# A change to a kernel

A Trainium2 kernel in raw Bass. Each change is traced through the code before it is run; then its result is given, and at the end why.

## The inputs

From the reference program:

~~~python
kernel_name = 'mk_macaron_d1_jaxref_r8_1e8380'
~~~

The reference program's inputs, by name, type and shape:

~~~text
L0_attn_x: float32 [32, 256, 128]
L0_attn_in_w1: float32 [512, 128]
L0_attn_conv_w1: float32 [256, 1, 4]
L0_attn_conv_b1: float32 [256]
L0_attn_xp_w1: float32 [40, 256]
L0_attn_dtp_w1: float32 [256, 8]
L0_attn_dtp_b1: float32 [256]
L0_attn_A_log1: float32 [256, 16]
L0_attn_Dvec1: float32 [256]
L0_attn_out_w1: float32 [128, 256]
L0_attn_in_w2: float32 [512, 128]
L0_attn_conv_w2: float32 [256, 1, 4]
L0_attn_conv_b2: float32 [256]
L0_attn_xp_w2: float32 [40, 256]
L0_attn_dtp_w2: float32 [256, 8]
L0_attn_dtp_b2: float32 [256]
L0_attn_A_log2: float32 [256, 16]
L0_attn_Dvec2: float32 [256]
L0_attn_out_w2: float32 [128, 256]
L0_ffn_gate_w: float32 [8, 128]
L0_ffn_wg: float32 [8, 512, 128]
L0_ffn_wu: float32 [8, 512, 128]
L0_ffn_wd: float32 [8, 128, 512]
~~~

## The kernel

This version passes the check below. Parts that the changes do not touch are left out, as marked.

~~~python
from contextlib import ExitStack
import concourse.bass as bass
from concourse import mybir
F32 = mybir.dt.float32
F32R = mybir.dt.float32r
I32 = mybir.dt.int32
U32 = mybir.dt.uint32
ALU = mybir.AluOpType
ACT = mybir.ActivationFunctionType
AX_X = mybir.AxisListType.X
P = 128
DMA = 16
EPS = 1e-5
DVE_PRE = [f"{s}{r}" for r in (0, 1) for s in ("lo", "delta")]
ACT_PRE = [f"{s}{r}" for r in (0, 1) for s in (
    "xc0_", "xc1_", "z0_", "z1_", "hi", "relu0_", "abs0_", "relu1_", "abs1_", "exp", "ln")]
PE_PRE = [f"{s}{r}" for r in (0, 1) for s in (
    "conv0_", "conv1_", "z0_", "z1_", "xdbl", "dt0_", "dt1_")]
# ... lines 19 to 39 stand in the diff
    if isinstance(value, int) and value <= 0:
        return
    eng.wait_ge(sem, value)
def macaron_kernel(nc, x, gateT, wgT, wuT, wdT, inT, xpT, dtpT, chan, outT, ident, tri, e_rank,
                   e_reset, tile_rank, dest, pad, out):
    T, D = x.shape
    L = 256
    NT = T // P
    NP = T // (2 * L)
    E = gateT.shape[1]
    I = wgT.shape[1] // E
    IC = I // P
    DI = inT.shape[2] // 2
    C = DI // P
    NS = 16
    RK = dtpT.shape[1]
    KW = 4
    BC = 2 * NS
    LOW = 2 * BC
    ROWS = LOW + BC + RK
    S = 2
    W = S * L
    G = 4
# ... lines 63 to 72 left out
    with ExitStack() as ctx:
# ... lines 74 to 77 left out
        X = sb("X", [P, NT, D])
        wgu = sb("wgu", [P, 2 * E * I])
        wg_sb, wu_sb = wgu[:, 0:E * I], wgu[:, E * I:2 * E * I]
        wd_sb = sb("wd_sb", [P, E * IC, D])
# ... lines 82 to 90 left out
        id_sb = sb("id_sb", [P, P])
# ... lines 92 to 99 left out
        sel = sb("sel", [ROWS, BC], F32R)
# ... lines 101 to 104 left out
        xn4 = sb("xn4", [P, G, D])
# ... lines 106 to 121 left out
        CW = C * W
        BUF = R * (3 * CW + W) + 3 * CW
        buf = sb("buf", [P, BUF])
        PARTS = 2 * TP + 2 * TP + 4 * I + 4 * I
        with nc.sbuf_tensor("parts", [P, PARTS], F32R) as parts:
# ... lines 127 to 142 left out
        COLS, NB, POOL_B = TILES * HT, 8, 6
# ... lines 144 to 162 left out
        hs = carve(0, R * CW).rearrange("p (b w) -> p b w", b=R)
        hC = carve(R * CW, R * CW).rearrange("p (b w) -> p b w", b=R)
        Cs = carve(2 * R * CW, R * W).rearrange("p (b w) -> p b w", b=R)
        rest = R * (2 * CW + W)
        prod = carve(rest, 2 * CW).rearrange("p (b w) -> p b w", b=2)
        Bs = carve(rest + 2 * CW, 2 * W).rearrange("p (b w) -> p b w", b=2)
        tmp = over[:, R * CW:(R + 1) * CW]
        xnT = carve(rest + 3 * CW, 2 * W).rearrange("p (b s t) -> p b s t", b=2, s=S)
        gat = carve(rest + 4 * CW, CW)
# ... lines 172 to 177 stand in the diff
        zs = [unit[1], unit[5]]
        delta = [unit[2], unit[6]]
# ... lines 180 to 186 stand in the diff
            hot_pe hot_part is_col hot_pool hot_act ids_ready
            stats_done dve_norm act_norm xt_pre vareps_done rstd_done xn_done xt_done xnT_done
            logit_done logits_act route_dve route_pe route_act xin0 xin1 xin2
            xin3 st0 st1 st2 st3 turned_pe xhi_act xlo_dve whi_act wlo_dve gate_pe up_pe
# ... lines 191 to 197 stand in the diff
        def _(sp):
            for dst, src in [(id_sb[:, :], ident), (tri_sb[:, :], tri), (gate_sb[:, :], gateT),
                             (rank_sb[:, :], e_rank), (er_sb[:, :], e_reset), (tn_sb[:, :], tile_rank),
                             (dest_sb[:, :, :], dest)]:
                sp.dma_start(dst, src).then_inc(s["loaded_s"], DMA)
            for j in range(4):
                t0, t1 = j * NT // 4, (j + 1) * NT // 4
                sp.dma_start(X[:, t0:t1, :], x[t0 * P:t1 * P, :].rearrange("(t p) d -> p t d", p=P)
                             ).then_inc(s[f"loaded_x{j}"], DMA)
            def store_tokens(m, g):
                sp.wait_ge(s["xn_done"], m * NG + g + 1)
# ... lines 209 to 212 left out
            sp.wait_ge(s["dtp_zeroed"], 1)
            for dst, src in [(in_sb[:, :, :], inT.rearrange("r p n -> p r n")),
# ... lines 215 to 219 left out
                sp.dma_start(dst, src).then_inc(s["loaded_m"], DMA)
            def outputs_there(m):
                for b in range(4):
                    sp.wait_ge(s[f"st{b}"], (m + 1) * TILES // 4 * HT * DMA)
# ... lines 224 to 226 left out
            sp.dma_start(y_pair[:, :, :, :], y_rows(0)).then_inc(s["y_pair_in"], DMA)
            def load_pair(p):
                sp.wait_ge(s["pair_added"], 2 * p)
                sp.sem_inc(s["fetch_turn"], 1)
                sp.dma_start(y_pair[:, :, :, :], y_rows(p)).then_inc(s["y_pair_in"], DMA)
            def store_rows(u, r):
                sp.wait_ge(s["bc_copied"], u + 1)
                sp.dma_start(rows[r, :, :], bc_out[:, :]).then_inc(s["bc_stored"], DMA)
            def fetch_C(u, r, n):
                if n == 0:
                    sp.wait_ge(s["bc_stored"], (u + 1) * DMA)
                    sp.sem_inc(s["fetch_turn"], 1)
                wait(sp, s["hC_ready"], u * NS + n + 1 - R)
                sp.dma_start(Cs[:, n % R, :], rows[r, NS + n:NS + n + 1, :].broadcast_to([P, W])
# ... lines 241 to 246 stand in the diff
            def pair_rows(p, last):
                for r in range(2):
                    u = p * 2 + r
                    for n in range(NS):
                        if n + FETCH_C < NS:
# ... lines 252 to 259 stand in the diff
                            store_rows(u + 1, 1 - r)
            store_rows(0, 0)
# ... lines 262 to 267 stand in the diff
            pair_rows(NP - 1, True)
# ... lines 269 to 274 stand in the diff
            for g in range(NG + 3):
                if g < NG:
                    if g >= 4:
                        sp.wait_ge(s["comb_done"], g - 3)
                    sp.dma_start(y_in[:, g % 4, :, :, :], y_rows(g)).then_inc(s[f"y_in{g % 4}"], DMA)
                if g >= 3:
                    h = g - 3
                    sp.wait_ge(s["comb_done"], h + 1)
                    sp.dma_start(out[h * G * P:(h + 1) * G * P, :].rearrange("(t p) d -> p t d", p=P),
                                 X[:, h * G:(h + 1) * G, :]).then_inc(s["stored"], DMA)
            sp.wait_ge(s["stored"], NG * DMA)
        @block.gpsimd
        def _(pool):
# ... lines 288 to 291 left out
            def moe(m):
# ... lines 293 to 297 left out
                for k in range(NBATCH):
                    pool.wait_ge(s["is_col"], m * NBATCH + k + 1)
                    wait(pool, s["hot_pe"], m * NBATCH + k - 1)
                    pool.tensor_tensor(hot_col[:, k % 2, 0:POOL_B, :], is_col[:, k % 2, 0:POOL_B, :],
                                       dest1[:, k * NB:k * NB + POOL_B].unsqueeze(2).broadcast_to([P, POOL_B, COLS]),
                                       ALU.mult).then_inc(s["hot_pool"], 1)
# ... lines 304 to 329 left out
            def rstd(p):
                pool.wait_ge(s["dve_norm"], done(DVE_NORM, "aggr", p))
                pool.sem_inc(s["rstd_turn"], 1)
                pool.tensor_scalar(ve[:, 0:G], MV[:, :, 1], EPS, None, ALU.add).then_inc(s["vareps_pre"], 1)
                pool.wait_ge(s["vareps_pre"], p + 1)
                pool.tensor_tensor(rs[:, 0:G], ve[:, 0:G], half[:, 0:G], ALU.pow).then_inc(s["rstd_pre"], 1)
            def product(p, r, n):
                u = p * 2 + r
                j = POOL_UNITS.index(n)
                turn = pool_before(u, n)
                pool.wait_ge(s[f"B_in{j % 2}"], (u * (len(POOL_UNITS) // 2) + j // 2 + 1) * DMA)
                if j >= 2:
                    pool.wait_ge(s["scan_done1"], u * NS + POOL_UNITS[j - 2] + 1)
                else:
                    wait(pool, s["scan_done1"], (u - 1) * NS + POOL_UNITS[j - 2] + 1)
                pool.wait_ge(s["du_done"], u + 1)
                pool.tensor_tensor(prod[:, j % 2, :].rearrange("p (c w) -> p c w", c=C),
                                   du[r].rearrange("p (c w) -> p c w", c=C),
                                   Bs[:, j % 2, :].unsqueeze(1).broadcast_to([P, C, W]),
                                   ALU.mult).then_inc(s["pool_mul_done"], 1)
            def times_C(p, r, n):
                u = p * 2 + r
                N = u * NS + n
                b = n % R
                pool.wait_ge(s["scan_done1"], N + 1)
                pool.wait_ge(s[f"C_in{b}"], (u * (NS // R) + n // R + 1) * DMA)
                wait(pool, s["y_done"], N + 1 - R)
                pool.tensor_tensor(hC[:, b, :].rearrange("p (c w) -> p c w", c=C),
                                   hs[:, b, :].rearrange("p (c w) -> p c w", c=C),
                                   Cs[:, b, :].unsqueeze(1).broadcast_to([P, C, W]),
                                   ALU.mult).then_inc(s["hC_ready"], 1)
# ... lines 361 to 375 left out
            def combine(p, k):
# ... lines 377 to 379 left out
                xt = X[:, bass.ds(p * G, G), :]
                pool.tensor_tensor(xt, xt, y_pair[:, :, k, :], ALU.add).then_inc(s["pair_added"], 1)
            def size_times_input(p, r):
                pool.wait_ge(s["dve_pre"], done(DVE_PRE, f"delta{r}", p))
                pool.tensor_tensor(du[r], delta[r], xc[r], ALU.mult).then_inc(s["du_done"], 1)
# ... lines 385 to 394 left out
        def _(dve):
# ... lines 396 to 408 left out
            def moe(m):
# ... lines 410 to 413 left out
                def moments(j):
# ... lines 415 to 428 left out
                    V.tensor_scalar(ve[:, q], ve[:, q], EPS, None, ALU.add).then_inc(s["vareps_done"], 1)
# ... lines 430 to 530 left out
                def low_w(i, q, e):
# ... lines 532 to 537 left out
                    V.tensor_copy(wd_e[:, q, :].rearrange("p (c d) -> p c d", d=D),
                                  wd_sb[:, bass.ds(e * IC, IC), :]).then_inc(s["wlo_dve"], 1)
                def hidden(i, b, h):
# ... lines 541 to 544 left out
                    V.tensor_tensor(hid[:, b, h * 2 * TP:(h + 1) * 2 * TP], sg[:, h, :], bank[2 + h][:, :],
                                    ALU.mult).then_inc(s["hid_dve"], 1)
                def four(k):
                    for q in range(4):
# ... lines 549 to 551 left out
                            e = expert_of(i + 1)
                            low_x(i + 1, (q + 1) % 2)
                        if more:
# ... lines 555 to 561 stand in the diff
                with dve.Fori(1, TILES // 4 - 1) as k:
                    four(k)
                four(TILES // 4 - 1)
            def combine(g, rows):
                for k in range(2):
                    for t in range(G):
                        xt = X[:, bass.ds(g * G + t, 1), :].rearrange("p t d -> p (t d)")
                        ins = V.scalar_tensor_tensor(out=xt, in0=rows[:, t, k, :], scalar=wt[:, k, bass.ds(g * G + t, 1)],
                                                     in1=xt, op0=ALU.mult, op1=ALU.add)
# ... lines 571 to 589 left out
            V.tensor_scalar(negA[:, :, :, :], negA[:, :, :, :], -1.0, None, ALU.mult).then_inc(s["negA_done"], 1)
# ... lines 591 to 599 left out
            def layernorm(p):
                wait(dve, s["act_norm"], done(ACT_NORM, "xn", p - 1))
# ... lines 602 to 606 left out
                dve.wait_ge(s["dve_norm"], done(DVE_NORM, "stats", p))
# ... lines 608 to 611 left out
            def mean_shift(p):
                dve.wait_ge(s["rstd_pre"], p + 1)
                dve.wait_ge(s["dve_norm"], done(DVE_NORM, "aggr", p))
                V.scalar_tensor_tensor(out=shift[:, :], in0=MV[:, :, 0], scalar=-1.0, in1=rs[:, 0:G],
                                       op0=ALU.mult, op1=ALU.mult).then_inc(s["dve_norm"], 1)
            def split_lo(p, r):
                dve.wait_ge(s["act_pre"], done(ACT_PRE, f"hi{r}", p))
                V.tensor_tensor(BCs[r][LOW:ROWS, :], bank[6][LOW:ROWS, :], BCs[r][LOW:ROWS, :].bitcast(F32),
                                ALU.subtract).then_inc(s["dve_pre"], 1)
            def step_size(p, r):
                dve.wait_ge(s["act_pre"], done(ACT_PRE, f"ln{r}", p))
                V.tensor_tensor(delta[r], delta[r], pairs[3][:, :], ALU.add).then_inc(s["dve_pre"], 1)
            def post_residual(u, p, r):
                dve.wait_ge(s["pe_post"], u + 1)
                xp4 = X[:, bass.ds(p * G, G), :]
                V.tensor_tensor(xp4, xp4, bank[7].rearrange("p (t d) -> p t d", t=G),
                                ALU.add).then_inc(s["res_done"], 1)
            def gate(u, r):
                dve.wait_ge(s["y_done"], (u + 1) * NS)
                wait(dve, s["pe_post"], u)
                for c in range(C):
                    ins = V.tensor_tensor(gat[:, c * W:(c + 1) * W], bank[4 + c], zs[r][:, c * W:(c + 1) * W], ALU.mult)
                ins.then_inc(s["gated"], 1)
            def product(p, r, n):
                u = p * 2 + r
                N = u * NS + n
                if n == 0:
                    dve.wait_ge(s["du_done"], u + 1)
# ... lines 640 to 646 stand in the diff
                b = n % R
                wait(dve, s["hC_ready"], N + 1 - R)
                if on_pool(n):
                    turn = pool_before(u, n)
                    dve.wait_ge(s["pool_mul_done"], turn + 1)
                    for c in range(C):
                        dve.wait_ge(s[f"dP_ready{c}"], turn + 1)
                        for q in range(S):
                            w = slice(c * W + q * L, c * W + (q + 1) * L)
                            ins = V.tensor_tensor_scan(hs[:, b, w], bank[c][:, q * L:(q + 1) * L],
# ... lines 657 to 669 stand in the diff
                    pv, rv = (p, 1) if r == 0 else (p + 1, 0)
                    prep = not (last and r == 1)
                    for n in range(NS):
                        scan(p, r, n)
                        if n == DVE_AT["gate"] and not (first and r == 0):
                            gate(u - 1, 1 - r)
# ... lines 676 to 682 stand in the diff
                                post_residual(u - 1, p - 1 if r == 0 else p, 1 - r)
                        if not prep:
                            continue
                        if n == DVE_AT["lo"]:
                            split_lo(pv, rv)
                        if n == DVE_AT["size"]:
                            step_size(pv, rv)
                        if r == 0 and not last:
# ... lines 691 to 704 left out
            dve.wait_ge(s["hC_ready"], 2 * NP * NS)
# ... lines 706 to 714 left out
        def _(act):
            A = nc.scalar
            def moe(m):
                def evacuate(g):
                    act.wait_ge(s["xt_done"], m * NG + g + 1)
                    wait(act, s["logit_done"], m * NG + g - 1)
                    A.activation(xnTr[:, g % 2, :], bank[g % 2], ACT.Copy).then_inc(s["xnT_done"], 1)
                def copy_logits(g):
                    act.wait_ge(s["logit_done"], m * NG + g + 1)
                    A.activation(LG[:, g * G:(g + 1) * G, :],
                                 bank[4 + g % 2][:, 0:G * E].rearrange("p (t e) -> p t e", e=E),
                                 ACT.Copy).then_inc(s["logits_act"], 1)
                evacuate(0)
                if m == 0:
                    for dst, src in [(wg_sb, wgT), (wu_sb, wuT), (wd_sb[:, :, :], wdT)]:
                        act.dma_start(dst, src).then_inc(s["loaded_w"], DMA)
# ... lines 731 to 735 left out
                A.activation(SLf[:, 1, :], SLf[:, 0, :], ACT.Exp).then_inc(s["route_act"], 1)
                NBATCH = 2 * NT // NB
                for k in range(NBATCH):
                    act.wait_ge(s["is_col"], m * NBATCH + k + 1)
                    wait(act, s["hot_pe"], m * NBATCH + k - 1)
                    for j in range(POOL_B, NB):
                        ins = A.activation(hot_col[:, k % 2, j, :], is_col[:, k % 2, j, :], ACT.Copy,
                                           scale=dest1[:, k * NB + j:k * NB + j + 1])
                    ins.then_inc(s["hot_act"], 1)
                act.wait_ge(s["experts_done"], m + 1)
                def high_x(i, b):
                    act.wait_ge(s["turned_pe"], m * TILES + i + 1)
                    wait(act, s["up_pe"], 2 * (m * TILES + i) - 2)
                    A.activation(x_hi[:, b, :], bank[6][:, 0:TP], ACT.Copy).then_inc(s["xhi_act"], 1)
# ... lines 750 to 757 left out
                def silu(i, h):
# ... lines 759 to 761 left out
                    A.activation(sg[:, h, :], bank[h][:, :], ACT.Silu).then_inc(s["silu_act"], 1)
                def copy_out(i, q, k):
                    act.wait_ge(s["down_pe"], m * TILES + i + 1)
                    wait(act, s[f"st{q}"], (m * (TILES // 4) + k) * HT * DMA)
                    A.activation(yo[:, q, :, :], bank[7][:, 0:HT * D].rearrange("p (h d) -> p h d", h=HT),
                                 ACT.Copy).then_inc(s["yo_act"], 1)
                def four(k):
                    for q in range(4):
# ... lines 770 to 773 left out
                            high_x(i + 1, (q + 1) % 2)
                            high_w(i + 1, (q + 1) % 2, e)
                        silu(i, 0)
# ... lines 777 to 783 stand in the diff
                with act.Fori(1, TILES // 4 - 1) as k:
                    four(k)
                four(TILES // 4 - 1)
# ... lines 787 to 789 left out
            A.activation(negA[:, :, :, :], ch[:, :, :, ALOG:ALOG + NS], ACT.Exp).then_inc(s["expA_done"], 1)
# ... lines 791 to 793 left out
            def normalise(p):
                act.wait_ge(s["dve_norm"], done(DVE_NORM, "shift", p))
                wait(act, s["xt_pre"], p)
                for t in range(G):
                    ins = A.activation(xn4[:, t, :], X[:, bass.ds(p * G + t, 1), :].rearrange("p t d -> p (t d)"),
                                       ACT.Identity, bias=shift[:, t:t + 1], scale=rs[:, t:t + 1])
                ins.then_inc(s["act_norm"], 1)
            def scale_outputs(p):
                act.wait_ge(s["y_pair_in"], (p + 1) * DMA)
                for t in range(G):
                    for k in range(2):
                        ins = A.activation(y_pair[:, t, k, :], y_pair[:, t, k, :], ACT.Copy,
                                           scale=wt[:, k, p * G + t:p * G + t + 1])
                ins.then_inc(s["y_scaled"], 1)
# ... lines 808 to 814 stand in the diff
                for c in range(C):
                    act.wait_ge(s["pe_pre"], done(PE_PRE, f"conv{c}_{r}", p))
                    step(A.activation(xc[r][:, c * W:(c + 1) * W], bank[6 + c], ACT.Silu, bias=ch[:, r, c, CB:CB + 1]))
                if not isinstance(p, int) or 2 * p + r >= 2:
                    act.wait_ge(s["gated"], 2 * p + r - 1)
                for c in range(C):
                    act.wait_ge(s["pe_pre"], done(PE_PRE, f"z{c}_{r}", p))
                    step(A.activation(zs[r][:, c * W:(c + 1) * W], bank[6 + c], ACT.Silu))
                A.preload_act_table_set("natural_log_exp_and_others")
            def split_hi(p, r):
                act.wait_ge(s["pe_pre"], done(PE_PRE, f"xdbl{r}", p))
                step(A.activation(BCs[r][:, :], bank[6][0:ROWS, :], ACT.Copy))
                wait(act, s["bc_stored"], (p * 2 + r) * DMA)
                A.activation(bc_out[:, :], bank[6][0:BC, :], ACT.Copy).then_inc(s["bc_copied"], 1)
            def softplus_parts(p, r):
                for c, bk in ((0, bank[6]), (1, bank[7])):
                    act.wait_ge(s["pe_pre"], done(PE_PRE, f"dt{c}_{r}", p))
# ... lines 832 to 835 left out
            def log1pexp(p, r):
                act.wait_ge(s["act_pre"], done(ACT_PRE, f"abs1_{r}", p))
                step(A.activation(tmp, tmp, ACT.Exp, scale=-1.0))
                act.wait_ge(s["act_pre"], done(ACT_PRE, f"exp{r}", p))
                step(A.activation(pairs[3][:, :], tmp, ACT.Ln, bias=1.0))
            def decay(p, r, n):
                u = p * 2 + r
                wait(act, s["scan_done1"], u * NS + n + 1 - R)
                if n == 0:
                    act.wait_ge(s["dve_pre"], done(DVE_PRE, f"delta{r}", p))
                for c in range(C):
                    ins = A.activation(dA[:, n % R, c, :, 1:],
                                       delta[r][:, c * W:(c + 1) * W].rearrange("p (s t) -> p s t", s=S)[:, :, 1:],
# ... lines 849 to 860 stand in the diff
                        if n + DECAY_LEAD < NS:
                            if not on_pool(n + DECAY_LEAD):
                                decay(p, r, n + DECAY_LEAD)
                        elif prep:
# ... lines 865 to 872 stand in the diff
                            split_hi(pv, rv)
                        if n == ACT_AT["parts"]:
                            softplus_parts(pv, rv)
                        if n == ACT_AT["ln"]:
                            log1pexp(pv, rv)
                        if r == 1 and n == ACT_AT["scale"] and p + 2 < NP:
                            scale_outputs(p + 2)
                        if r == 0 and not last:
                            if n == ACT_AT["xn"]:
                                normalise(p + 1)
                            if n == ACT_AT["xnT"]:
# ... lines 884 to 886 left out
            normT(0)
            silus(0, 0)
            split_hi(0, 0)
# ... lines 890 to 895 stand in the diff
            for p in range(1, NP - 1):
                pair(p, False, False)
            pair(NP - 1, False, True)
# ... lines 899 to 901 left out
        def _(pe):
            M = nc.tensor
            pe.wait_ge(s["loaded_s"], 7 * DMA)
            pe.wait_ge(s["consts"], 2)
            def moe(m):
                def turn(g):
# ... lines 908 to 931 left out
                M.matmul(bank[6][:, 0:E * NT], tri_sb[:, :], flat, start=True, stop=True).then_inc(s["route_pe"], 1)
                M.matmul(bank[7][:, 0:E * NT], ones_sb[:, :], flat, start=True, stop=True).then_inc(s["route_pe"], 1)
                NBATCH = 2 * NT // NB
                for k in range(NBATCH):
                    pe.wait_ge(s["hot_part"], m * NBATCH + k + 1)
                    pe.wait_ge(s["hot_pool"], m * NBATCH + k + 1)
                    pe.wait_ge(s["hot_act"], m * NBATCH + k + 1)
                    for j in range(NB):
                        ins = M.matmul(bank[4][:, 0:COLS], hot_part[:, k % 2, j, :], hot_col[:, k % 2, j, :],
# ... lines 941 to 947 stand in the diff
                    for h in range(HT):
                        ins = M.transpose(bank[6][:, h * P:(h + 1) * P], xin[:, q, h, 0:D], id_sb[:, :])
                    ins.then_inc(s["turned_pe"], 1)
                def product(bk, b, at):
                    for c in range(2):
                        cols = slice(at + c * P, at + (c + 1) * P)
                        for j, (w, xx) in enumerate(((w_hi, x_hi), (w_hi, x_lo), (w_lo, x_hi))):
                            ins = M.matmul(bk[:, c * TP:(c + 1) * TP], w[:, b, cols],
# ... lines 956 to 996 left out
            def turn_norm(p):
                pe.wait_ge(s["act_norm"], done(ACT_NORM, "xn", p))
# ... lines 999 to 1005 stand in the diff
                    pe.wait_ge(s["act_norm"], done(ACT_NORM, "xnTrev", p))
                    if r == 1:
# ... lines 1008 to 1013 stand in the diff
                                   start=(j == 0), stop=(j == KW - 1), skip_group_check=True)
                if half == 1:
                    ins.then_inc(s["pe_pre"], 1)
            def project_z(p, r):
                for c in range(C):
                    pe.wait_ge(s["act_pre"], done(ACT_PRE, f"xc{c}_{r}", p))
                    M.matmul(bank[6 + c], in_sb[:, r, DI + c * P:DI + (c + 1) * P],
                             xnT[:, r, :, :].rearrange("p s t -> p (s t)"),
                             start=True, stop=True).then_inc(s["pe_pre"], 1)
            def project_x(p, r):
                pe.wait_ge(s["act_pre"], done(ACT_PRE, f"z0_{r}", p))
# ... lines 1025 to 1028 left out
            def project_dt(p, r):
                pe.wait_ge(s["dve_pre"], done(DVE_PRE, f"lo{r}", p))
                pe.wait_ge(s["bc_copied"], p * 2 + r + 1)
                pe.wait_ge(s["act_pre"], done(ACT_PRE, f"z1_{r}", p))
# ... lines 1033 to 1038 left out
            def project_out(u, r, after):
                pe.wait_ge(s["gated"], u + 1)
                after()
                for t in range(G):
                    for c in range(C):
                        ins = M.matmul(bank[7][:, t * D:(t + 1) * D], gat[:, c * W + t * P:c * W + (t + 1) * P],
                                       out_sb[:, r, c, :], start=(c == 0), stop=(c == C - 1))
                ins.then_inc(s["pe_post"], 1)
            def spread(p, r, n):
# ... lines 1048 to 1055 stand in the diff
                if n == 0:
                    wait(pe, s["gated"], p * 2 + r)
                    for c in range(C):
                        M.matmul(bank[4 + c], skip_sb[:, r, c, :], xc[r][:, c * W:(c + 1) * W],
                                 start=True, stop=False, skip_group_check=True)
                pe.wait_ge(s["hC_ready"], N + 1)
                for c in range(C):
                    ins = M.matmul(bank[4 + c], id_sb[:, :], hC[:, n % R, c * W:(c + 1) * W],
                                   start=False, stop=(n == NS - 1), skip_group_check=True)
                ins.then_inc(s["y_done"], 1)
            def sums(p, r, n, first):
                if n >= SUM_LAG:
# ... lines 1068 to 1086 stand in the diff
                            if n == PE_AT["z"]:
                                project_z(pv, rv)
                            if n == PE_AT["xdbl"]:
                                project_x(pv, rv)
                            if n == PE_AT["dt"]:
                                project_dt(pv, rv)
                        if n == PE_AT["out"] and not (first and r == 0):
                            project_out(u - 1, 1 - r, lambda: pe.wait_ge(
                                s["act_pre"], done(ACT_PRE, f"z1_{rv}", pv)) if prep else None)
                        if n == PE_AT["xt"] and r == 0 and not last:
# ... lines 1097 to 1102 stand in the diff
                         start=True, stop=True).then_inc(s["taps_spread"], 1)
            pe.wait_ge(s["taps_ready"], 1)
            turn_norm(0)
            for k in range(2 * C):
                convolve(0, 0, k // 2, k % 2)
# ... lines 1108 to 1115 stand in the diff
                pair(p, False, False)
            pair(NP - 1, False, True)
            for n in range(NS - SUM_LAG, NS):
# ... lines 1119 to 1123 left out
def kernel(**inputs):
# ... lines 1125 to 1129 left out
    T, D = x.shape[0] * x.shape[1], x.shape[2]
    wg, wu, wd = a["ffn_wg"], a["ffn_wu"], a["ffn_wd"]
    E, I, _ = wg.shape
    NT, IC = T // P, I // P
    NS, RK = a["attn_A_log1"].shape[1], a["attn_dtp_w1"].shape[1]
    DI = a["attn_A_log1"].shape[0]
    C = DI // P
# ... lines 1137 to 1179 left out
~~~

## The check

Each version is built for the chip and then run in the instruction-level simulator with its race detector on. The run must end, and the outputs must be finite and agree with the reference within bounds. A version can fail by a data race, a semaphore race, a deadlock, NaN or inf, wrong values, a read of memory that it has not written, or a refusal by the build. The simulator fills memory that was never written with NaN and refuses most reads of bytes that still belong to an earlier tile. The race detector takes semaphore waits and drains, with what follows from them, as order. Queue order serves between TensorE's matmuls and transposes, except in the row-tile case below; on another engine it does not order a compute instruction's write after an earlier compute instruction's read, whatever the distance. It also counts as data races, when nothing orders them, two engines on one PSUM bank and 32-partition quadrant, reads included; two matmuls from different row tiles of one tiling mode into one bank and quadrant; and two Pool instructions in which different Q7 cores both read or both write the same 16 partitions, the cores being counted from each operand's start partition. A wait on an engine's compute instruction covers its earlier compute instructions. Most reads of SBUF or PSUM bytes last written under another tensor's name are refused, padding included.

## Change 1, to the kernel above

~~~diff
--- before.py
+++ after.py
@@ -19,21 +19,42 @@
 DVE_NORM = ["stats", "aggr", "shift"]
 ACT_NORM = ["xn", "xnT", "xnTrev"]
 DVE_AT = {"gate": 2, "stats": 5, "lo": 8, "res": 8, "shift": 9, "size": 12}
-POOL_AT = {"first": 0, "second": 1, "rstd": 7, "du": 13}
-ACT_AT = {"silus": 4, "hi": 7, "parts": 10, "ln": 11, "xn": 12, "scale": 13, "xnT": 15}
-PE_AT = {"conv": 0, "z": 5, "xdbl": 6, "out": 7, "dt": 9, "xt": 13}
+POOL_AT = {"first": 1, "second": 2, "rstd": 7, "du": 13}
+ACT_AT = {"duT": 1, "silus": 4, "hi": 7, "parts": 10, "ln": 11, "xn": 12, "scale": 13, "BT": 14, "xnT": 15}
+PE_AT = {"conv": 0, "z": 5, "xdbl": 6, "out": 7, "dt": 9, "xt": 13, "BT": 14}
 SP_AT = {"pair": 3, "rows": 9}
 NSTATE = 16
-POOL_UNITS = (5, 8, 11, 14)
-MUL_LEAD, SPREAD_LEAD, FETCH_C, FETCH_B, DECAY_LEAD, SUM_LAG = 3, 2, 3, 5, 3, 2
+POOL_UNITS = (3, 6, 9, 12)
+TURN_UNITS = (5, 8, 10, 14, 15)
+VECTOR_UNITS = tuple(n for n in range(NSTATE) if n not in POOL_UNITS + TURN_UNITS)
+MUL_LEAD, FETCH_C, FETCH_B, DECAY_LEAD, TURN_LEAD, SUM_LAG = 3, 3, 5, 3, 2, 2
 def pool_before(u, n):
     whole, part = divmod(n, NSTATE)
     return (u + whole) * len(POOL_UNITS) + sum(m < part for m in POOL_UNITS)
 def on_pool(n):
     return n % NSTATE in POOL_UNITS
+def on_turn(n):
+    return n % NSTATE in TURN_UNITS
+def on_vector(n):
+    return n % NSTATE in VECTOR_UNITS
 def vector_before(u, n):
     whole, part = divmod(n, NSTATE)
-    return (u + whole) * (NSTATE - len(POOL_UNITS)) + sum(m not in POOL_UNITS for m in range(part))
+    return (u + whole) * len(VECTOR_UNITS) + sum(m < part for m in VECTOR_UNITS)
+def turn_before(u, n):
+    whole, part = divmod(n, NSTATE)
+    return (u + whole) * len(TURN_UNITS) + sum(m < part for m in TURN_UNITS)
+def decays_before(u, n):
+    return vector_before(u, n) + turn_before(u, n)
+def spread_lead(n):
+    return 1 if on_vector(n - 1) else 2
+def first_bank(n):
+    n = n % NSTATE
+    return 3 if n in TURN_UNITS and n - 1 not in TURN_UNITS else 0
+def last_in_first_bank(N):
+    before = N - 1
+    while before >= 0 and first_bank(before) != first_bank(N):
+        before -= 1
+    return before + 1
 def done(steps, name, turn):
     return turn * len(steps) + steps.index(name) + 1
 def wait(eng, sem, value):
@@ -172,6 +193,10 @@
         assert rest + 5 * CW + 2 * KW * DI == BUF and 14256 + TILES * E <= BUF - 2 * KW * DI
         tapW = carve(BUF - 2 * KW * DI, 2 * KW * DI).rearrange("p (r j d) -> p r j d", r=2, j=KW)
         tap_diag = carve(BUF - 2 * KW * DI, 2 * KW * DI).rearrange("p (k j d) -> p k j d", k=2 * C, j=KW)
+        wd_flat = wd_sb[:, :, :].rearrange("p k d -> p (k d)")
+        duT = wd_flat[:, 0:CW].rearrange("p (t c d) -> p t c d", t=G, c=C)
+        bT = wd_flat[:, CW:3 * CW].rearrange("p (b t c d) -> p b t c d", b=2, t=G, c=C)
+        BT = wd_flat[:, 3 * CW:3 * CW + G * BC]
         BCs = [sb(f"BCs{r}", [ROWS, W], F32R) for r in (0, 1)]
         bc_out = sb("bc_out", [BC, W])
         xc = [unit[0], unit[4]]
@@ -180,7 +205,7 @@
         du = [unit[3], unit[7]]
         pairs = [ctx.enter_context(nc.psum_tensor(f"bank{2 * i}_{2 * i + 1}", [P, 1024], F32)) for i in range(4)]
         bank = [pairs[i // 2][:, (i % 2) * 512:(i % 2 + 1) * 512] for i in range(8)]
-        B_bank = bank[2:4]
+        B_bank = bank[2]
         names = """
             fetch_turn rstd_turn out_turn aggr_turn loaded_x0 loaded_x1 loaded_x2 loaded_x3 loaded_s loaded_m
             loaded_w pad_in y_pair_in y_scaled y_in0 y_in1 y_in2 y_in3 consts xn_stored0 xn_stored1 xn_stored2 xn_stored3 iota_done
@@ -191,7 +216,8 @@
             silu_act hid_dve down_pe yo_act comb_done comb_first stored diff_done mask_done slots_done
             experts_done expA_done pair_added dtp_zeroed diag_ready taps_spread taps_ready skip_ready gated du_done dve_pre
             act_pre pe_pre vareps_pre rstd_pre res_done pe_post negA_done bcB_ready bc_copied bc_stored C_in0 C_in1 C_in2 C_in3 B_in0 B_in1 dA_ready
-            dP_ready0 dP_ready1 mul_done pool_mul_done scan_done0 scan_done1 hC_ready y_done""".split()
+            dP_ready0 dP_ready1 mul_done pool_mul_done scan_done0 scan_done1 hC_ready y_done
+            duT_pe duT_act BT_pe BT_act bT_ready bT_turned0 bT_turned1""".split()
         s = {n: sem(n) for n in names}
         block = ctx.enter_context(nc.Block())
         @block.sync
@@ -241,6 +267,7 @@
                              ).then_inc(s[f"C_in{n % R}"], DMA)
             def fetch_B(u, r, n):
                 j = POOL_UNITS.index(n)
+                sp.wait_ge(s["bc_stored"], (u + 1) * DMA)
                 wait(sp, s["pool_mul_done"], pool_before(u, n) - 1)
                 sp.dma_start(Bs[:, j % 2, :], rows[r, n:n + 1, :].broadcast_to([P, W])
                              ).then_inc(s[f"B_in{j % 2}"], DMA)
@@ -252,8 +279,11 @@
                             fetch_C(u, r, n + FETCH_C)
                         elif not (last and r == 1):
                             fetch_C(u + 1, 1 - r, n + FETCH_C - NS)
-                        if n + FETCH_B < NS and on_pool(n + FETCH_B):
-                            fetch_B(u, r, n + FETCH_B)
+                        if n + FETCH_B < NS:
+                            if on_pool(n + FETCH_B):
+                                fetch_B(u, r, n + FETCH_B)
+                        elif on_pool(n + FETCH_B) and not (last and r == 1):
+                            fetch_B(u + 1, 1 - r, n + FETCH_B - NS)
                         if n == SP_AT["pair"] and r == 0 and not (last or isinstance(p, int) and p == NP - 2):
                             load_pair(p + 2)
                         if n == SP_AT["rows"] and not (last and r == 1):
@@ -262,6 +292,9 @@
             load_pair(1)
             for n in range(FETCH_C):
                 fetch_C(0, 0, n)
+            for n in range(FETCH_B):
+                if on_pool(n):
+                    fetch_B(0, 0, n)
             pair_rows(0, False)
             for p in range(1, NP - 1):
                 pair_rows(p, False)
@@ -269,6 +302,7 @@
             sp.wait_ge(s["gated"], 2 * NP)
             sp.dma_start(wg_sb, wgT).then_inc(s["loaded_w"], DMA)
             sp.dma_start(wu_sb, wuT).then_inc(s["loaded_w"], DMA)
+            sp.dma_start(wd_sb[:, :, :], wdT).then_inc(s["loaded_w"], DMA)
             for g in range(NG):
                 store_tokens(1, g)
             outputs_there(1)
@@ -555,7 +589,7 @@
                             low_w(i + 1, (q + 1) % 4, e)
                         hidden(i, q % 2, 0)
                         hidden(i, q % 2, 1)
-                dve.wait_ge(s["loaded_w"], (3 + 2 * m) * DMA)
+                dve.wait_ge(s["loaded_w"], (3 + 3 * m) * DMA)
                 low_x(0, 0)
                 low_w(0, 0, expert_of(0))
                 four(0)
@@ -640,7 +674,7 @@
                 dve.wait_ge(s["bcB_ready"], vector_before(u, n) + 1)
                 for c in range(C):
                     wait(dve, s[f"scan_done{c}"], N)
-                    V.tensor_tensor(bank[c], du[r][:, c * W:(c + 1) * W], B_bank[vector_before(0, n) % 2], ALU.mult).then_inc(s["mul_done"], 1)
+                    V.tensor_tensor(bank[c], du[r][:, c * W:(c + 1) * W], B_bank, ALU.mult).then_inc(s["mul_done"], 1)
             def scan(p, r, n):
                 u = p * 2 + r
                 N = u * NS + n
@@ -657,13 +691,15 @@
                                                        prod[:, POOL_UNITS.index(n) % 2, w], 0.0, ALU.mult, ALU.add)
                         ins.then_inc(s[f"scan_done{c}"], 1)
                 else:
-                    turn = vector_before(u, n)
-                    dve.wait_ge(s["dA_ready"], turn + 1)
+                    dve.wait_ge(s["dA_ready"], decays_before(u, n) + 1)
                     for c in range(C):
                         w = slice(c * W, (c + 1) * W)
-                        dve.wait_ge(s["mul_done"], 2 * turn + c + 1)
+                        if on_turn(n):
+                            dve.wait_ge(s[f"bT_turned{c}"], turn_before(u, n) + 1)
+                        else:
+                            dve.wait_ge(s["mul_done"], 2 * vector_before(u, n) + c + 1)
                         V.tensor_tensor_scan(hs[:, b, w], dA[:, b, c, :, :].rearrange("p s t -> p (s t)"),
-                                             bank[c], 0.0, ALU.mult, ALU.add).then_inc(s[f"scan_done{c}"], 1)
+                                             bank[c or first_bank(n)], 0.0, ALU.mult, ALU.add).then_inc(s[f"scan_done{c}"], 1)
             def pair(p, first, last):
                 for r in range(2):
                     u = p * 2 + r
@@ -676,7 +712,7 @@
                         if n == NS - 1:
                             if prep:
                                 product(pv, rv, 0)
-                        elif not on_pool(n + 1):
+                        elif on_vector(n + 1):
                             product(p, r, n + 1)
                         if not (first and r == 0):
                             if n == DVE_AT["res"]:
@@ -777,7 +813,7 @@
                         if not (isinstance(i, int) and i == 0):
                             copy_out(i - 1, (q - 1) % 4, k if q else k - 1)
                         silu(i, 1)
-                act.wait_ge(s["loaded_w"], (3 + 2 * m) * DMA)
+                act.wait_ge(s["loaded_w"], (3 + 3 * m) * DMA)
                 high_x(0, 0)
                 high_w(0, 0, expert_of(0))
                 four(0)
@@ -808,7 +844,7 @@
             def normT(p):
                 act.wait_ge(s["xt_pre"], p + 1)
                 wait(act, s["pe_pre"], done(PE_PRE, "z1_1", p - 1))
-                src = bank[7].rearrange("p (s t) -> p s t", s=S)
+                src = bank[6].rearrange("p (s t) -> p s t", s=S)
                 A.activation(xnT[:, 0, :, :], src, ACT.Copy).then_inc(s["act_norm"], 1)
                 A.activation(xnT[:, 1, :, ::-1], src, ACT.Copy).then_inc(s["act_norm"], 1)
             def silus(p, r):
@@ -849,12 +885,29 @@
                                        ACT.Exp, scale=negA[:, r, c, n:n + 1])
                 ins.then_inc(s["dA_ready"], 1)
             def decay_to_bank(p, r, n):
+                N = p * 2 * NS + r * NS + n
                 for c in range(C):
-                    act.wait_ge(s[f"scan_done{c}"], p * 2 * NS + r * NS + n)
+                    act.wait_ge(s[f"scan_done{c}"], N if c else last_in_first_bank(N))
                     A.activation(bank[c], delta[r][:, c * W:(c + 1) * W], ACT.Exp,
                                  scale=negA[:, r, c, n:n + 1]).then_inc(s[f"dP_ready{c}"], 1)
+            def copy_BT(u):
+                act.wait_ge(s["BT_pe"], u + 1)
+                A.activation(BT, bank[7][:, 0:G * BC], ACT.Copy).then_inc(s["BT_act"], 1)
+            def copy_duT(u, c):
+                act.wait_ge(s["duT_pe"], 2 * u + c + 1)
+                A.activation(duT[:, :, c, :], bank[7].rearrange("p (t d) -> p t d", t=G), ACT.Copy
+                             ).then_inc(s["duT_act"], 1)
+            def scale_duT(u, n):
+                k = turn_before(u, n)
+                for c in range(C):
+                    wait(act, s[f"bT_turned{c}"], k - 1)
+                for t in range(G):
+                    ins = A.activation(bT[:, k % 2, t, :, :], duT[:, t, :, :], ACT.Copy,
+                                       scale=BT[:, t * BC + n:t * BC + n + 1])
+                ins.then_inc(s["bT_ready"], 1)
             def pair(p, first, last):
                 for r in range(2):
+                    u = p * 2 + r
                     pv, rv = (p, 1) if r == 0 else (p + 1, 0)
                     prep = not (last and r == 1)
                     for n in range(NS):
@@ -865,8 +918,15 @@
                             decay(pv, rv, n + DECAY_LEAD - NS)
                         if n + 1 < NS and on_pool(n + 1):
                             decay_to_bank(p, r, n + 1)
+                        if n == ACT_AT["duT"]:
+                            for c in range(C):
+                                copy_duT(u, c)
+                        if n + TURN_LEAD < NS and on_turn(n + TURN_LEAD):
+                            scale_duT(u, n + TURN_LEAD)
                         if not prep:
                             continue
+                        if n == ACT_AT["BT"]:
+                            copy_BT(u + 1)
                         if n == ACT_AT["silus"]:
                             silus(pv, rv)
                         if n == ACT_AT["hi"]:
@@ -890,6 +950,7 @@
             softplus_parts(0, 0)
             log1pexp(0, 0)
             scale_outputs(1)
+            copy_BT(0)
             for n in range(DECAY_LEAD):
                 decay(0, 0, n)
             pair(0, True, False)
@@ -941,7 +1002,7 @@
                                        start=(k == 0 and j == 0), stop=(k == NBATCH - 1 and j == NB - 1))
                     ins.then_inc(s["hot_pe"], 1)
                 pe.wait_ge(s["experts_done"], m + 1)
-                pe.wait_ge(s["loaded_w"], (3 + 2 * m) * DMA)
+                pe.wait_ge(s["loaded_w"], (3 + 3 * m) * DMA)
                 def turn_slots(i, q, k):
                     pe.wait_ge(s[f"xin{q}"], (m * (TILES // 4) + k + 1) * HT * DMA)
                     wait(pe, s["xlo_dve"], m * TILES + i)
@@ -999,7 +1060,7 @@
                 if not (isinstance(p, int) and p == 0):
                     pe.wait_ge(s["dve_pre"], done(DVE_PRE, "delta1", p - 1))
                 for t in range(G):
-                    ins = M.transpose(bank[7][:, t * P:(t + 1) * P], xn4[:, t, :], id_sb[:, :])
+                    ins = M.transpose(bank[6][:, t * P:(t + 1) * P], xn4[:, t, :], id_sb[:, :])
                 ins.then_inc(s["xt_pre"], 1)
             def convolve(p, r, c, half):
                 if half == 0:
@@ -1008,6 +1069,8 @@
                         pe.wait_ge(s["dve_pre"], done(DVE_PRE, "delta0", p))
                     elif not (isinstance(p, int) and p == 0):
                         pe.wait_ge(s["dve_pre"], done(DVE_PRE, "delta1", p - 1))
+                    if c == 1:
+                        wait(pe, s["duT_act"], 2 * (p * 2 + r))
                 acc = bank[6 + c].rearrange("p (s t) -> p s t", s=S)
                 for j in (2 * half, 2 * half + 1):
                     ins = M.matmul(acc[:, :, j:], tapW[:, r, KW - 1 - j, c * P:(c + 1) * P], xnT[:, r, :, 0:L - j],
@@ -1048,8 +1111,8 @@
                 turn = vector_before(p * 2 + r, n)
                 if n == 0:
                     pe.wait_ge(s["dve_pre"], done(DVE_PRE, f"lo{r}", p))
-                wait(pe, s["mul_done"], 2 * (turn - 1))
-                M.matmul(B_bank[vector_before(0, n) % 2], sel[:, n:n + 1].broadcast_to([ROWS, P]), BCs[r][:, :],
+                wait(pe, s["mul_done"], 2 * turn)
+                M.matmul(B_bank, sel[:, n:n + 1].broadcast_to([ROWS, P]), BCs[r][:, :],
                          start=True, stop=True).then_inc(s["bcB_ready"], 1)
             def sum_states(p, r, n):
                 N = p * 2 * NS + r * NS + n
@@ -1068,19 +1131,48 @@
                     sum_states(p, r, n - SUM_LAG)
                 elif not (first and r == 0):
                     sum_states(p if r else p - 1, 1 - r, n - SUM_LAG + NS)
+            def turn_B(p, r):
+                u = p * 2 + r
+                pe.wait_ge(s["dve_pre"], done(DVE_PRE, f"delta{r}", p))
+                pe.wait_ge(s["bc_copied"], u + 1)
+                for t in range(G):
+                    ins = M.transpose(bank[7][:, t * BC:(t + 1) * BC], bc_out[:, t * P:(t + 1) * P], id_sb[0:BC, 0:BC])
+                ins.then_inc(s["BT_pe"], 1)
+            def turn_du(u, r, c):
+                pe.wait_ge(s["du_done"], u + 1)
+                pe.wait_ge(s["BT_act"], u + 1)
+                wait(pe, s["duT_act"], 2 * u + c)
+                for t in range(G):
+                    ins = M.transpose(bank[7][:, t * P:(t + 1) * P], du[r][:, c * W + t * P:c * W + (t + 1) * P],
+                                      id_sb[:, :])
+                ins.then_inc(s["duT_pe"], 1)
+            def turn_back(u, n, c):
+                N = u * NS + n
+                k = turn_before(u, n)
+                pe.wait_ge(s["bT_ready"], k + 1)
+                wait(pe, s[f"scan_done{c}"], N if c else last_in_first_bank(N))
+                for t in range(G):
+                    ins = M.transpose(bank[c or first_bank(n)][:, t * P:(t + 1) * P], bT[:, k % 2, t, c, :], id_sb[:, :])
+                ins.then_inc(s[f"bT_turned{c}"], 1)
             def pair(p, first, last):
                 for r in range(2):
                     u = p * 2 + r
                     pv, rv = (p, 1) if r == 0 else (p + 1, 0)
                     prep = not (last and r == 1)
                     for n in range(NS):
-                        if n + SPREAD_LEAD < NS:
-                            if not on_pool(n + SPREAD_LEAD):
-                                spread(p, r, n + SPREAD_LEAD)
-                        elif prep:
-                            spread(pv, rv, n + SPREAD_LEAD - NS)
+                        for m in (n + 1, n + 2):
+                            if on_vector(m) and m - spread_lead(m) == n:
+                                if m < NS:
+                                    spread(p, r, m)
+                                elif prep:
+                                    spread(pv, rv, m - NS)
+                        turns = n + 1 < NS and on_turn(n + 1)
+                        if turns:
+                            turn_back(u, n + 1, 0)
                         if n != SUM_LAG:
                             sums(p, r, n, first)
+                        if turns:
+                            turn_back(u, n + 1, 1)
                         if prep:
                             if 0 <= n - PE_AT["conv"] < 2 * C:
                                 convolve(pv, rv, (n - PE_AT["conv"]) // 2, (n - PE_AT["conv"]) % 2)
@@ -1097,6 +1189,10 @@
                             turn_norm(p + 1)
                         if n == SUM_LAG:
                             sums(p, r, n, first)
+                        if n < C:
+                            turn_du(u, r, n)
+                        if prep and n == PE_AT["BT"]:
+                            turn_B(pv, rv)
             pe.wait_ge(s["diag_ready"], 1)
             for k in range(2 * C):
                 M.matmul(bank[k], ones_sb[:, :], tap_diag[:, k, :, :].rearrange("p j d -> p (j d)"),
@@ -1108,8 +1204,8 @@
             project_z(0, 0)
             project_x(0, 0)
             project_dt(0, 0)
-            for n in range(SPREAD_LEAD):
-                spread(0, 0, n)
+            turn_B(0, 0)
+            spread(0, 0, 0)
             pe.wait_ge(s["skip_ready"], 1)
             pair(0, True, False)
             for p in range(1, NP - 1):
~~~

### Trace

1. The hunks, in order.
- Constants: POOL_UNITS becomes (3,6,9,12) and TURN_UNITS (5,8,10,14,15), so VECTOR_UNITS is (0,1,2,4,7,11,13). New helpers count turns and choose a bank.
- Views: `duT`, `bT` and `BT` are laid over `wd_sb`.
- `B_bank` shrinks to bank 2. Seven semaphores are added.
- SP: `fetch_B` waits `bc_stored` and crosses unit ends. `wdT` is reloaded late.
- `loaded_w` targets become 3+3m on DVE, ACT and PE.
- DVE: the product reads one B bank. A turn scan reads bank 3 or 0, and bank 1.
- ACT: `normT` reads bank 6. `copy_BT`, `copy_duT` and `scale_duT` are new, and `decay_to_bank` waits per bank.
- PE: `turn_norm` goes to bank 6. `convolve` waits `duT_act`. `spread` waits 2*turn, with a varying lead. `turn_B`, `turn_du` and `turn_back` are new.

2. Do the counts agree? Each unit has 7 vector, 5 turn and 4 pool states. ACT calls `decay` for every state off the pool list, which is 12 per unit, and `decays_before` counts vector plus turn, also 12. `mul_done` gains 14 per unit, matching `2 * vector_before(u, n) + c + 1`. `bT_turned` gains 5 per channel block.

3. Spread leads. `m=1` goes out at n=0, 2 at 1, 4 at 2, 7 at 5, 11 at 9, 13 at 11, and the next unit's 0 at n=14. The prologue issues state 0. Each after that has bank 2 freed by `wait(pe, s["mul_done"], 2 * turn)`. For state 2 that is product(1), issued by DVE after scan 0, so no cycle forms.

4. Banks 0, 1 and 3. `first_bank` gives 3 for 5, 8, 10 and 14, and 0 for 15. At u=0, n=8, `last_in_first_bank(8)` walks back to 5 and returns 6, so scan 5 is finished before bank 3 is rewritten. At n=15 it returns 14 (scan 13). Pool state 6 on bank 0 waits for 5, which is scan 4. Bank 1 always waits for N. DVE products wait all earlier scans. The loop inside the helper needs an integer N, and `for p in range(1, NP - 1)` supplies it.

5. Bank 7. In unit u, `turn_du(u, r, 0)` at n=0 waits `BT_act`, and block 1 waits `duT_act >= 2u+1`. `convolve` with c=1 at n=2 waits `duT_act >= 2(u+1)`, since `pv, rv` name the next unit. In the final unit no convolution runs. `project_out` at n=7 still follows `turn_back` of state 5, whose `bT_ready` covers both ACT copies. `turn_B` at n=14 waits delta, so `pairs[3]` has been read and the residual is past. `turn_norm` in bank 6 also follows delta, and the next convolution waits `xnTrev`. No conflict is found.

6. Is `bc_out` overwritten while PE reads it? ACT writes it again in the next `split_hi`, after `copy_BT`, whose `act.wait_ge(s["BT_pe"], u + 1)` orders the read first.

7. Space and reload. `bT` and `BT` end at 3*1024+128 = 3200 words. The line that defines `unit` is left out. If its eight CW-word units span `wgu`, E*I is 4096, and `wd_sb` would then hold 4096 words at D=128, IC=4. The late `wdT` load follows `gated` 2*NP, which is behind every PE sum and turn. `loaded_w` reaches 6*DMA for m=1, matching 3+3m.

8. Can the engines stall on each other? PE n=9 waits scan 9 for state 10. Scan 9 needs `dP_ready` from ACT n=8, which needs scan 8, which needs the turn made at PE n=7. `copy_duT` at ACT n=1 waits PE n=1, where spread(2) needs product(1) from DVE n=0. At n=14 ACT waits `BT_pe`; PE first makes turn 15 from `bT_ready` of ACT n=13, and needs scan 14, whose decay was issued at ACT n=11. `fetch_B(u+1, ..., 3)` at SP n=14 needs `bc_stored`, issued at n=9. No cycle appears.

9. WAR on the ACT scratch. `BT` is rewritten at n=14 after `scale_duT(u,15)` at n=13. `BT_pe` follows `turn_back(u,15)`, which waited `bT_ready`, so the order holds. `duT` is rewritten at the next n=1 after `duT_pe`, behind the same turn. `bT` slots wait `bT_turned >= k-1`, that is, turn k-2 complete.

10. RAW on the same scratch. `BT` written by `copy_BT(u)` raises `BT_act`. `turn_du` waits it and raises `duT_pe`, on which ACT waits, so `BT` is ordered before `scale_duT`. Block 0 of `duT` is ordered too: `turn_du(u,r,1)` waits `duT_act >= 2u+1`, and ACT then waits `duT_pe >= 2u+2`.

11. What orders block 1? `copy_duT(u, 1)` writes `duT[:, :, 1, :]` at ACT n=1. `scale_duT(u, 5)` at n=3 reads `duT[:, t, :, :]`, both blocks. Its only wait is `bT_turned{c} >= k-1`; with u=0, k=0 it is skipped, and with u=1, k=5 it asks for 4, a turn of the previous unit.

12. Does an ACT wait between them carry the order? At n=2, `decay(5)` waits `scan_done1 >= 16u+2` and `decay_to_bank(3)` waits scan 2. Scan 2 needs decay 2 (issued in the previous unit or the prologue), product 2 and spread 2. Spread 2 stands at the start of PE n=1, ahead of the second `turn_du`. `hC_ready` for scan 2 reaches back to the previous unit. At n=3, state 6 is a pool state, so `decay` is not called, and state 4 is not, so `decay_to_bank` is not called either. PE does wait `duT_act >= 2u+2` in the convolution at n=2, but nothing that ACT awaits by n=3 follows it.

13. Is queue order enough here? Four ACT instructions lie between. The check takes semaphore waits and drains as order and grants queue order to TensorE. The Trainium skill's VectorE page reports that engine's pipeline flush not making a same-engine read-after-write safe, with a ScalarE accumulator output read stale as the next `scale`. It also reports one intervening DVE op removing the stale read, so distance may save the bytes on the chip, but that is not a wait. The kernel itself waits in the like case: `log1pexp` waits `exp{r}` before `Ln` reads `tmp`. The suspicion stays open as an unordered write and read of `duT` in SBUF on ACT.

14. Legality of the new operands. The `turn_B` input is [32,128] with a 32x32 identity, giving 128x32 in one bank. ACT scales are [P,1] in SBUF. Each DVE scan or product has one PSUM input. All close.

15. Weighing. Values, banks, counts and progress hold together. The remaining fault is the missing wait between `copy_duT(u, 1)` and the first `scale_duT` of each unit, present in every unit. The forecast is a data race on `duT`. The doubt is whether the detector accepts an in-order ACT read after a write at that distance.

Verdict before the run: it fails with a data race (chance of passing: 40 in 100).

### Result

The version failed with a data race.

~~~text
RaceCondition: Single-core race (core 0)
READ(wd_sb) without proper synchronization with prior op WRITE(wd_sb) which is Activation instruction #546, but this READ is only synchronized with Activation instructions through #545.
Prior Instruction I-15061 : ACT Activation wait:S[duT_pe]>=2 out=[dt.float32@wd_sb_set+128:[[4096, 128], [256, 4], [1, 128]]] in=[dt.float32@bank6_7_set+512:[[1024, 128], [1, 512]], 0, 1, 0] func=ActivationFunctionType.Copy  update:S[duT_act]++1
Current Instruction I-15069 : ACT Activation out=[dt.float32@wd_sb_set+1024:[[4096, 128], [1, 256]]] in=[dt.float32@wd_sb_set:[[4096, 128], [1, 256]], 0, dt.float32@wd_sb_set+3077:[[4096, 128], [1, 1]], 0] func=ActivationFunctionType.Copy 
~~~

## Trying a fix

Step 11 found this. I-15061 is `copy_duT(0, 1)`, counted by `duT_act`; I-15069 is the first activation of `scale_duT(0, 5)`, since 3077 is `BT` at 3072 plus state 5. That reader must wait `duT_act >= 2 * (u + 1)`.

~~~diff
--- before.py
+++ after.py
@@ -902,4 +902,5 @@
                 for c in range(C):
                     wait(act, s[f"bT_turned{c}"], k - 1)
+                act.wait_ge(s["duT_act"], 2 * (u + 1))
                 for t in range(G):
                     ins = A.activation(bT[:, k % 2, t, :, :], duT[:, t, :, :], ACT.Copy,
~~~

Each unit raises `duT_act` twice, so the wait covers both block copies before any scaled read, in every unit. ACT issues them at n=1, before the first `scale_duT` at n=3, so no cycle arises and no space is used. `BT` is ordered through `BT_act` and `duT_pe`. The run stopped in unit 0, so a later bank or buffer fault could still be hidden, but the traced orders make a pass likely. Chance of passing: 85 in 100.

The patched version passed the check.

The pass confirms that `duT_act` at `2 * (u + 1)` orders the copies before the scaled reads; the patched version was not run on a chip. It cures the fault and keeps the whole change. Later calls in the unit find the count already reached, so one wait in `pair`, before the call at n=3, would also do.

## Why change 1 failed

The deciding rule comes from the check's text: semaphore waits and drains are order, and on an engine other than TensorE queue order does not stand in for them. Nothing protected this pair before, because the change brought in both the write and the read.

Chip harm is unclear. The VectorE page's reports, weighed in step 13, leave it open with four ACT activations in between.

The trace in hindsight. Steps 11 to 13 decided it, and they hold. The message's "through #545" fits step 10: block 0 is ordered and block 1 is not. The result answers step 13's question and settles step 15's doubt about the detector: four activations between write and read are not taken as order. The patched version's pass bears out step 15 that values, banks, counts and progress hold together. Its "present in every unit" follows from the code, but the failing run shows it for unit 0 only. Step 7 guessed the layout of `unit`; the row of 4096 words in the message agrees with its total. The scan limit in step 12 assumes R is 4, whose definition is left out.

To carry over. When a change makes an engine other than TensorE write a scratch tile and read it back, at whatever distance, check for a semaphore wait or a drain that covers the last write, directly or through a later instruction; a wait that covers only the earlier block leaves the last one unordered.
